# A change to a kernel

A Trainium2 kernel in raw Bass. Each change is traced through the code before it is run; then its result is given, and at the end why.

## The inputs

From the reference program:

~~~python
kernel_name = 'mk_cond_seq_d4_seqx_r4_a5e1bf'
~~~

The reference program's inputs, by name, type and shape:

~~~text
x: float32 [8, 512, 256]
cond_256: float32 [8, 64]
L0_cond_norm_w: float32 [256, 64]
L0_cond_up_w: float32 [2048, 256]
L0_cond_down_w: float32 [256, 1024]
L1_cond_Wd: float32 [128, 256]
L1_cond_bd: float32 [128]
L1_cond_Wu: float32 [256, 128]
L1_cond_bu: float32 [256]
L1_cond_Wdd: float32 [32768, 64]
L1_cond_bdd: float32 [32768]
L1_cond_Wdu: float32 [32768, 64]
L1_cond_bdu: float32 [32768]
L2_cond_attn_gamma_w: float32 [256, 64]
L2_cond_attn_beta_w: float32 [256, 64]
L2_cond_W_q: float32 [256, 256]
L2_cond_W_k: float32 [256, 256]
L2_cond_W_v: float32 [256, 256]
L2_cond_W_o: float32 [256, 256]
L2_cond_attn_alpha_w: float32 [256, 64]
L2_cond_ffn_gamma_w: float32 [256, 64]
L2_cond_ffn_beta_w: float32 [256, 64]
L2_cond_gate_w: float32 [1024, 256]
L2_cond_hidden_w: float32 [1024, 256]
L2_cond_out_w: float32 [256, 1024]
L2_cond_out_b: float32 [256]
L2_cond_ffn_alpha_w: float32 [256, 64]
L3_cond_weight: float32 [256]
L3_cond_bias: float32 [256]
L3_cond_lin_w: float32 [256, 64]
L3_cond_lin_b: float32 [256]
~~~

## The kernel

This version passes the check below. Parts that the changes do not touch are left out, as marked.

~~~python
from contextlib import ExitStack
import concourse.bass as bass
from concourse import mybir
F32 = mybir.dt.float32
F32R = mybir.dt.float32r
BF16 = mybir.dt.bfloat16
ACT = mybir.ActivationFunctionType
ALU = mybir.AluOpType
AX = mybir.AxisListType.X
P = 128
NB, L, D = 8, 512, 256
KD = D // P
# ... lines 13 to 16 left out
NH, DH = 16, 16
GH = 4
NG = NH // GH
KT = L // P
NT = NB * KT
SLOTS = 3
QROWS = SLOTS * DH
MPARTS = 2
SROWS = QROWS + MPARTS
HALF = P // 2
STORES = 2
LEAD = 7
BLK = 32
# ... lines 30 to 45 left out
def build(nc, x, xT, condT, cond_w, vec, up_wT, down_wT, gen_w, gen_base, gen_bias,
          wqT, wkT, wvT, woT, gate_wT, hid_wT, out_wT, outT):
    ctx = ExitStack()
    with ctx:
# ... lines 50 to 53 left out
        def pb(c, name, shape, dt=F32):
            names[0] += 1
            return c.enter_context(nc.psum_tensor(f"{name}_{names[0]}", shape, dt))
# ... lines 57 to 68 left out
        shared = sb(ctx, "shared", [P, NB * KT * D])
# ... lines 70 to 75 left out
        qo_dram = nc.dram_tensor("q_parts", [NB, NH, QROWS, L], F32, kind="Internal").ap()
        ko_dram = nc.dram_tensor("k_parts", [NB, NH, QROWS, L], F32, kind="Internal").ap()
        gen_dram = nc.dram_tensor("generated", [2, NB, P, 256], F32, kind="Internal").ap()
        den_dram = nc.dram_tensor("denominators", [NB, NH, L], F32, kind="Internal").ap()
        rec_dram = nc.dram_tensor("reciprocals", [NB, NH, L], F32, kind="Internal").ap()
        max_dram = nc.dram_tensor("maxima", [NB, NG, MPARTS, BLK, P // BLK, BLK], F32, kind="Internal").ap()
        all_stages(nc, ExitStack(), sb, pb, sem, x, xT, condT, cond_w, vec, up_wT, down_wT,
# ... lines 83 to 85 left out
def all_stages(nc, ctx, sb, pb, sem, x, xT, condT, cond_w, vec, up_wT, down_wT,
# ... lines 87 to 89 left out
    with ctx:
# ... lines 91 to 95 left out
        ssq = sb(ctx, "ssq", [P, NT])
        rms = sb(ctx, "rms", [P, NT])
        r0 = sb(ctx, "r0", [P, NT])
# ... lines 99 to 107 left out
        mx = [sb(ctx, f"mx{i}", [P, BLK]) for i in range(2)]
        mT = sb(ctx, "mT", [P, BLK])
        dens = sb(ctx, "dens", [P, NH * L // P])
# ... lines 111 to 141 left out
        vtmp = at("vtmp", [P, KT, D])
# ... lines 143 to 156 left out
        xtok = shared[:].rearrange("p (b t d) -> p b t d", b=NB, t=KT)
# ... lines 158 to 172 left out
        qring = at("qring", [P, NG, GH // 2, L], F32R)
        kring = at("kring", [P, NG, GH // 2, L], F32R)
        pbuf = [shared[:].rearrange("p (a k t) -> p a k t", a=GH, k=KT),
                at("pbuf1", [P, GH, KT, L])[:]]
        RING = NG * GH // 2 * L * 4
# ... lines 178 to 190 left out
        region(EARLY + 2 * RING, GH * KT * L * 4)
        ffn_hi[1] = at("ffn_hi1", [P, KD, L], F32R)
        ffn_lo[1] = at("ffn_lo1", [P, KD, L], F32R)
        p_hi = [at(f"p_hi{i}", [P, L], F32R) for i in range(4)]
        p_lo = [at(f"p_lo{i}", [P, L], F32R) for i in range(4)]
        sum_hi = at("sum_hi", [P, L], F32R)
        sum_lo = at("sum_lo", [P, L], F32R)
        silu = [shared[:, n * L:(n + 1) * L] for n in range(2)]
        p_f = shared[:, 2 * L:3 * L]
        xsum = shared[:, 3 * L:4 * L]
        rstd = shared[:, 4 * L:5 * L]
        d = shared[:, 5 * L:7 * L].rearrange("p (k t) -> p k t", k=KD)
        fsq = shared[:, 7 * L:9 * L].rearrange("p (k t) -> p k t", k=KD)
        region(EARLY + 2 * RING + GH * KT * L * 4, EARLY + LATE - (EARLY + 2 * RING + GH * KT * L * 4))
        vaug = at("vaug", [P, KT, NH, DH + 1])
        oaug = [at(f"oaug{i}", [P, L]) for i in range(2)]
        opk = at("opk", [P, KD, L])
        with ExitStack() as banks:
            gate_ps = pb(banks, "gate_ps", [P, FF])
            val_ps = pb(banks, "val_ps", [P, FF])
            qT_ps = pb(banks, "qT_ps", [P, KF, P], BF16)
# ... lines 212 to 222 stand in the diff
            "up0_loaded up1_loaded up2_loaded up3_loaded down_loaded norm_loaded small_loaded cond_zeroed cond_loaded xT0_loaded xT1_loaded x0_loaded xT_loaded x_loaded "
            "chunk0_loaded chunk1_loaded base_loaded consts up_hi up_lo down_abs wsum wq_chain down_q "
            "cond_ps cv cvx c3 sq_chain ssq r0sq r0 xs_f xs_hi xs gate_done gelu val_done h qchain q "
            "qT_ps qT down x1 x1T_ps x1T gen_zeroed gen_ps gen gen0_stored gen1_stored gen_loaded gend basev").split()}
        S = {n: sem(ctx, "b_" + n) for n in (
            "wv av_zeroed minus vaug_ones raw_hi raw_lo setup "
            "x1_hi x1_lo g_hi g_lo l1d_ps dn_f dn_hi dn_lo l1u_ps x2 sqa addA suma_ps lna rn "
            "t h h_hi h_lo qk_ps qk_hi qk_lo qk0_out qk1_out v_ps vtmp vaug "
            "mx_zeroed mx_ready mx_free mT m_hi m_lo max_out "
            "st_ready exp av_step oaug oden0_out oden1_out opk0_in opk1_in dens_in lnd rcp rec_out den_in on on_hi on_lo op_ps x3 "
            "sqf addF sumf_ps lnf rf").split()}
        ring = [sem(ctx, f"b_ring{g}_loaded") for g in range(NG)]
        mrow = [sem(ctx, f"b_mrow{g}_loaded") for g in range(NG)]
        F = {n: sem(ctx, "c_" + n) for n in (
            "w_hi w_lo t h gate_done silu hid_done pf p_hi p_lo out_step "
            "xb x4 added sum_hi sum_lo stat d sq ln rstd e fin stored").split()}
        block = ctx.enter_context(nc.Block())
        def up_cols(n):
            c = (n + 2) % 4 * 512
            return slice(c, c + 512)
# ... lines 243 to 246 left out
        def opening(step):
            order = [(j, i) for j in (-1, 0) for i in range(NH)]
# ... lines 249 to 254 left out
        def behind(j):
            return 2 if isinstance(j, int) and j == NB else 0
        def iterations(eng):
            for j in (1, 2):
                yield flags(j)
            with eng.Fori(3, NB - 1) as j:
                yield (j, True, True, True, True)
            for j in (NB - 1, NB):
                yield flags(j)
        def wait(eng, name, count):
            if not (isinstance(count, int) and count <= 0):
                eng.wait_ge(S[name], count)
        def wait_apart(eng, name, count, held):
            if isinstance(count, int):
                return wait(eng, name, count)
            value = eng.to_reg(count)
            eng.wait_ge(*held)
            eng.wait_ge(S[name], value)
        def one(ap, i):
            return ap[:, bass.ds(i, 1)]
        def x_of(b, k):
# ... lines 276 to 288 stand in the diff
                eng.wait_ge(S[f"opk{par}_in"], 128 * (f + 1))
            engine.tensor_tensor(opk[:], opk[:], hf[:], ALU.mult).then_inc(S["on"], 1)
        def low_heads(engine, eng, f):
            wait(eng, "on_hi", f + 1)
            engine.tensor_tensor(m_lo[:], opk[:], m_hi[:].bitcast(F32), ALU.subtract).then_inc(S["on_lo"], 1)
        ALL_SCORES = KT * NH * NB
        ALL_STEPS = 4 * NG * NB
        def batches(eng):
            yield 0, 0, True, False
            yield 1, 1, True, True
            with eng.Fori(1, NB // 2 - 1) as pair:
                for par in range(2):
                    yield 2 * pair + par, par, True, True
            yield NB - 2, 0, True, True
            yield NB - 1, 1, True, True
        stat = (av_ps, misc)
        halves = [(hh, slice(hh * L // 2, (hh + 1) * L // 2)) for hh in range(2)]
        def both(ap):
            return ap.unsqueeze(1).broadcast_to([P, KD, ap.shape[1]])
        def wait_ffn(eng, name, count):
            if not (isinstance(count, int) and count <= 0):
# ... lines 310 to 321 left out
        def _(sp):
# ... lines 323 to 340 left out
            for cc in range(2, NCHUNK):
                sp.wait_ge(A["gen_ps"], ROUNDS * (cc - 1))
                sp.dma_start(chunk[cc % 2][:], gen_w[cc]).then_inc(A[f"chunk{cc % 2}_loaded"], 16)
                if cc == 4:
                    sp.wait_ge(A["x1"], 2 * KT)
# ... lines 346 to 351 left out
            def load_ring(b, g):
                if isinstance(b, int) and b == 0:
                    sp.wait_ge(A["val_done"], NT)
                else:
                    wait_apart(sp, "st_ready", 2 * (NH * (b - 1) + GH * (g + 1)), (S["raw_lo"], 3))
                for par in range(2):
                    sp.wait_ge(S[f"qk{par}_out"], 16 * 2 * STORES * (b + 1))
                for dram, dst in ((qo_dram, qring), (ko_dram, kring)):
                    heads = dram[bass.ds(b, 1), g * GH:(g + 1) * GH, :, :].rearrange(
                        "a (c s) r q -> s (a r) c q", s=2)
                    for s in range(2):
                        sp.dma_start(dst[s * HALF:s * HALF + QROWS, g].bitcast(F32), heads[s]).then_inc(ring[g], 16)
            def store_max(b, g):
                wait(sp, "m_lo", NG * b + g + 1)
# ... lines 366 to 368 left out
            def load_max(b, g):
                wait(sp, "max_out", 16 * MPARTS * (NG * b + g + 1))
                rows = max_dram[bass.ds(b, 1), g].rearrange("a m (s r) n q -> (a m) s (r n q)", r=GH // 2 * KT)
                for s in range(2):
                    row = s * HALF + QROWS
                    sp.dma_start(qring[row:row + MPARTS, g].rearrange("m c q -> m (c q)").bitcast(F32), rows[:, s]) \
# ... lines 375 to 384 left out
            def store_heads(b, g):
                wait(sp, "oaug", NG * b + g + 1)
                if g == 0:
                    wait(sp, "on_lo", b)
                sp.dma_start(den_dram[bass.ds(b, 1), GH * g:GH * (g + 1), :].rearrange("a h q -> (a h) q"),
                             oaug[g % 2][DH:DH + 97:32, :]).then_inc(S[f"oden{g % 2}_out"], 16)
                for a in range(GH):
                    h = GH * g + a
                    sp.dma_start(opk[(h % 8) * DH:(h % 8 + 1) * DH, h // 8, :], oaug[g % 2][32 * a:32 * a + DH, :]) \
                        .then_inc(S[f"opk{g % 2}_in"], 16)
            def spread_sums(f, p):
                if p is not None:
# ... lines 397 to 403 left out
            def compact(dram, f):
                return dram[bass.ds(f, 1)].rearrange("a h (r c) -> (a h r) c", c=NH * L // P)
            def gather_sums(f):
                for half in range(2):
                    wait_apart(sp, f"oden{half}_out", 16 * NG // 2 * (f + 1), (S["raw_lo"], 3))
# ... lines 409 to 413 left out
            def key_units():
                sp.wait_ge(S["minus"], 1)
                for s in range(2):
                    for part in range(MPARTS):
                        row = s * HALF + QROWS + part
                        sp.dma_start(kring[row:row + 1].bitcast(F32), dens[0:HALF, :]).then_inc(S["setup"], 16)
            def step(j, has_a, has_p, has_b, has_f, i):
                b, p, f = j - 1, j, j - 2
                if i == 0 and has_b:
# ... lines 423 to 425 left out
                if i in (1, 5, 9) and has_b:
                    store_max(b, (i + 3) // 4)
                if i in (2, 6, 10) and has_b:
                    load_max(b, (i + 2) // 4)
                if 2 <= i < 6 and has_p:
# ... lines 431 to 437 left out
                if i == 7 and has_p:
                    load_ring(p, 0)
                    if isinstance(j, int) and j == 0:
                        key_units()
                if i == 7 and has_f:
                    spread_sums(f, p if has_p else None)
                if i == 7 and has_p:
                    load_ring(p, 1)
                if i == 10 and has_b:
                    store_heads(b, 0)
                if i == 11 and has_p:
                    load_ring(p, 2)
                if i == 11 and has_b:
                    store_heads(b, 1)
                if i == 13 and has_p:
                    store_max(p, 0)
                if i == 14 and has_p:
# ... lines 455 to 464 left out
            opening(step)(0, NH - 1)
            for turn in iterations(sp):
                for i in range(NH):
                    step(*turn, i)
                    if i in (2, 7, 10) and isinstance(turn[0], int) and turn[0] == NB:
                        load_ffn_weights((2, 7, 10).index(i))
            for i in range(NH):
# ... lines 472 to 483 left out
        def _(pool):
# ... lines 485 to 496 left out
            for m in mx:
# ... lines 498 to 500 left out
            def split_max(G, b, g):
                wait_apart(pool, "max_out", 16 * MPARTS * G, (S["mx_zeroed"], 2))
                wait_apart(pool, "mT", G + 1, (S["mx_zeroed"], 2))
                nc.gpsimd.tensor_copy(mparts[:, 0], mT[:]).then_inc(S["m_hi"], 1)
                wait_apart(pool, "m_hi", G + 1, (S["mx_zeroed"], 2))
                sub(mparts[:, 1], mT[:], mparts[:, 0].bitcast(F32)).then_inc(S["m_lo"], 1)
            def step(j, has_a, has_p, has_b, has_f, i):
                a, p, b, f = j + 1, j, j - 1, j - 2
                if i == 0 and has_p:
# ... lines 510 to 512 left out
                if isinstance(j, int) and j == 1 and i == 0:
                    pool.wait_ge(S["vaug_ones"], 1)
                if i < KT and has_b:
                    wait(pool, "vtmp", 2 * b + i // 2 + 1)
                    wait_apart(pool, "av_step", 4 * (NG * b - 1) + i + 1, (S["mx_zeroed"], 2))
                    nc.gpsimd.tensor_copy(vaug[:, i, :, 0:DH], vtmp[:, i].rearrange("p (h d) -> p h d", d=DH)) \
                        .then_inc(S["vaug"], 1)
                if i == 1 and has_a:
                    wait(pool, "g_hi", a + 1)
                    sub(g_lo[:], one(gen, a).rearrange("p a n -> p (a n)"), g_hi[:].bitcast(F32)) \
                        .then_inc(S["g_lo"], 1)
                if i == 5 and has_a:
                    wait(pool, "x1_hi", a + 1)
                    sub(m_lo[:], x_all(a), m_hi[:].bitcast(F32)).then_inc(S["x1_lo"], 1)
                if i == 8 and has_a:
                    wait(pool, "dn_hi", a + 1)
                    sub(dn_lo, tmp[:], dn_hi.bitcast(F32)).then_inc(S["dn_lo"], 1)
                if i == 9 and has_f:
                    normalise_heads(nc.gpsimd, pool, f)
                if i == 10 and has_f:
                    low_heads(nc.gpsimd, pool, f)
                if i == 12 and has_a:
                    wait(pool, "sqa", a + 1)
                    nc.gpsimd.tensor_tensor(tmp[:], hf[:, 0], hf[:, 1], ALU.add).then_inc(S["addA"], 1)
                if i == 14 and has_f:
                    wait(pool, "sqf", f + 1)
# ... lines 539 to 547 stand in the diff
                        wait_apart(pool, "addF", f + 1, (S["mx_zeroed"], 2))
                    for k in range(KD):
                        nc.gpsimd.tensor_tensor(hf[:, k], x_of(a, k), rn[:], ALU.mult).then_inc(S["t"], 1)
            for n, w in enumerate("qko"):
                wait(pool, "raw_hi", n + 1)
                sub(w_lo[w][:].rearrange("p k n -> p (k n)"), shared[:, n * 512:(n + 1) * 512],
                    w_hi[w][:].rearrange("p k n -> p (k n)").bitcast(F32)).then_inc(S["raw_lo"], 1)
            opening(step)(0, NH - 1)
            pool.wait_ge(A["down"], NT)
            nc.gpsimd.memset(vaug[:], 1.0).then_inc(S["vaug_ones"], 1)
            for turn in iterations(pool):
                for i in range(NH):
                    step(*turn, i)
            for i in range(NH):
                step(*ending, i)
        @block.scalar
        def _(act):
            act.dma_start(condw[:, 0], cond_w[0]).then_inc(A["norm_loaded"], 16)
            act.wait_ge(A["cond_zeroed"], 1)
            act.dma_start(cond_diag[0:C, 0, :], condT).then_inc(A["cond_loaded"], 16)
            act.dma_start(cond_diag[C:2 * C, 1, :], condT).then_inc(A["cond_loaded"], 16)
# ... lines 569 to 577 left out
            def squares(n0, n1):
                for n in range(n0, n1):
                    if n:
                        act.wait_ge(A["sq_chain"], n)
                    nc.scalar.activation(sq[:], xtok[:, n // KT, n % KT], ACT.Square,
# ... lines 583 to 597 left out
            squares(0, KT)
            roots(0, KT)
# ... lines 600 to 608 left out
            def evac_qT(n):
                act.wait_ge(A["qT_ps"], n + 1)
                if not (isinstance(n, int) and n == 0):
# ... lines 612 to 618 left out
            def store_round(cc, r):
                act.wait_ge(A["gen_ps"], ROUNDS * cc + r + 1)
                if not (isinstance(cc, int) and cc == 0):
# ... lines 622 to 630 left out
                act.wait_ge(wload, 64)
                for w in names:
                    n = "qko".index(w)
                    nc.scalar.activation(w_hi[w][:].rearrange("p k n -> p (k n)"), raw[:, n * 512:(n + 1) * 512],
                                         ACT.Copy).then_inc(S["raw_hi"], 1)
            def copy(out, in_):
                return nc.scalar.activation(out, in_, ACT.Copy)
            def evac_heads(b, g):
                wait(act, "av_step", 4 * (NG * b + g + 1))
                wait(act, f"opk{g % 2}_in", 64 * (2 * b + g // 2))
                wait(act, f"oden{g % 2}_out", 16 * (2 * b + g // 2))
                copy(oaug[g % 2][:], av_ps[:]).then_inc(S["oaug"], 1)
            def log_mean(out, ps, ready, count, name):
                wait(act, ready, count)
                nc.scalar.activation(out, ps, ACT.Ln, bias=eps6[:]).then_inc(S[name], 1)
            def root(out, count, ln_name, name):
                wait_apart(act, ln_name, count, (S["raw_hi"], 3))
                nc.scalar.activation(out, out, ACT.Exp, scale=-0.5).then_inc(S[name], 1)
            def inverse_root(f):
                log_mean(one(gen, f).rearrange("p a n -> p (a n)"), misc[:], "sumf_ps", f + 1, "lnf")
# ... lines 651 to 662 stand in the diff
                    if m == 0:
                        wait(act, "l1u_ps", KD * (p + 1))
                    wait(act, f"qk{m % 2}_out", 16 * STORES * (2 * p + m // 2))
                    copy(stage[m % 2][:, 0], misc[:]).then_inc(S["qk_hi"], 1)
                if i == 5 and has_a:
                    wait(act, "qk_ps", 4 * a)
                    copy(m_hi[:], x_all(a)).then_inc(S["x1_hi"], 1)
                if i in (6, 7) and has_p:
                    u = i - 6
                    wait(act, "v_ps", 2 * p + u + 1)
                    wait(act, "vaug", KT * p)
                    copy(vtmp[:, 2 * u:2 * u + 2].rearrange("p t n -> p (t n)"), misc[:]).then_inc(S["vtmp"], 1)
                if i == 8 and has_a:
                    wait(act, "l1d_ps", a + 1)
                    nc.scalar.activation(tmp[:], misc[:], ACT.Relu, bias=vecs[:, V_BD, 0:1]) \
                        .then_inc(S["dn_f"], 1)
                    wait(act, "dn_f", a + 1)
                    if has_p:
                        wait(act, "qk0_out", 16 * STORES * 2 * (p + 1))
                    copy(dn_hi, tmp[:]).then_inc(S["dn_hi"], 1)
                if i == 10 + behind(j) and has_f:
                    wait(act, "on", f + 1)
                    copy(m_hi[:], opk[:]).then_inc(S["on_hi"], 1)
                if i == 14 and isinstance(j, int) and j < 1:
                    nc.scalar.preload_act_table_set("natural_log_exp_and_others")
                if i == 14 and has_a:
                    log_mean(rn[:], misc[:], "suma_ps", a + 1, "lna")
                if i == 15 and has_f and not behind(j):
                    inverse_root(f)
                if has_b:
                    h = NH * b + i
                    g = i // GH
                    if i % GH == 0:
                        wait(act, "av_step", 4 * (NG * b + g - 1))
                    if isinstance(b, int) and b == 0 and i == 0:
                        wait(act, "raw_lo", 3)
                    for half in range(2):
# ... lines 700 to 705 stand in the diff
                    wait_apart(act, "lnd", f + 1, (S["raw_hi"], 3))
                    nc.scalar.activation(dens[:], dens[:], ACT.Exp, scale=-1.0).then_inc(S["rcp"], 1)
                if i == 0 and has_p:
                    for k in range(KD):
                        wait(act, "h", KD * p + k + 1)
                        copy(m_hi[:, k], hf[:, k]).then_inc(S["h_hi"], 1)
                if i == 1 and has_a:
                    act.wait_ge(A["gend"], a + 1 if isinstance(a, int) else NB)
                    wait(act, "l1u_ps", 2 * a)
                    copy(g_hi[:], one(gen, a).rearrange("p a n -> p (a n)")).then_inc(S["g_hi"], 1)
                if i == 14 and has_a:
                    root(rn[:], a + 1, "lna", "rn")
                if i == 11 and has_a:
                    if has_f:
                        wait(act, "on", f + 1)
                    wait_apart(act, "x2", KD * (a + 1), (S["raw_hi"], 3))
                    nc.scalar.activation(hf[:], x_all(a), ACT.Square).then_inc(S["sqa"], 1)
                if i == 13 + behind(j) and has_f:
                    wait(act, "x3", KD * (f + 1))
                    if has_a:
# ... lines 726 to 729 left out
                if i in (7, 11, 15) and has_b:
                    evac_heads(b, i // 4 - 1)
            upto = opening(step)
            for i in range(NB // 2):
                first, last = i == 0, i == NB // 2 - 1
                for c in range(2):
                    for t in range(KT):
# ... lines 737 to 742 left out
                        if not first or u >= 3:
                            evac_x1T(n - 3, (2 * i + (u - 3) // KT) if u >= 3 else 2 * i - 1, (t - 3) % KT)
# ... lines 745 to 757 left out
                        if first and u == 2:
                            act.wait_ge(A["x_loaded"], 16 * (NB - 1))
                            squares(KT, 4 * KT)
                        if first and u == 3:
                            squares(4 * KT, NT)
                            roots(KT, NT)
# ... lines 764 to 771 left out
            evac_qT(NT - 2)
            evac_x1T(NT - 3, NB - 1, 1)
            upto(0, 6)
            evac_qT(NT - 1)
            evac_x1T(NT - 2, NB - 1, 2)
            upto(0, 8)
            evac_x1T(NT - 1, NB - 1, 3)
            upto(0, NH - 1)
            for turn in iterations(act):
                for i in range(NH):
                    step(*turn, i)
            for b, par, makes, ends in batches(act):
                for f in range(KF):
                    n = KF * b + f
                    if makes:
                        wait_ffn(act, "gate_done", n + 1)
                        wait_ffn(act, "pf", n - 1)
                        nc.scalar.activation(silu[f % 2], fgate_ps[f % 2], ACT.Silu).then_inc(F["silu"], 1)
                    if isinstance(b, int) and (b, f) in ACT_LAST:
                        if ACT_LAST[b, f] in (5, 15):
                            nc.scalar.preload_act_table_set("natural_log_exp_and_others")
# ... lines 793 to 799 left out
                        wait_ffn(act, "d", b)
                        nc.scalar.activation(fsq, d, ACT.Square).then_inc(F["sq"], 1)
                    if makes:
                        wait_ffn(act, "pf", n + 1)
                        wait_ffn(act, "out_step", n - 3)
                        nc.scalar.activation(p_hi[f % 4][:], p_f, ACT.Copy).then_inc(F["p_hi"], 1)
                    if f == 2 and makes:
                        for k in range(KD):
                            wait_ffn(act, "t", KD * b + k + 1)
                            nc.scalar.activation(x_of(b, k), x_of(b, k), ACT.Identity,
                                                 bias=afob[:, k, bass.ds(b, 1)]).then_inc(F["xb"], 1)
                    if f == 5 and ends:
                        if not (isinstance(b, int) and b == 1):
                            nc.scalar.preload_act_table_set("natural_log_exp_and_others")
                        wait_ffn(act, "stat", 2 * b)
                        nc.scalar.activation(rstd, av_ps[:], ACT.Ln, bias=eps5[:]).then_inc(F["ln"], 1)
                        wait_ffn(act, "ln", b)
                        nc.scalar.activation(rstd, rstd, ACT.Exp, scale=-0.5).then_inc(F["rstd"], 1)
                    if f == 7 and ends:
                        wait_ffn(act, "e", b)
# ... lines 820 to 829 stand in the diff
                wait_ffn(act, "ln", NB + hh)
                nc.scalar.activation(rstd[:, cs], rstd[:, cs], ACT.Exp, scale=-0.5).then_inc(F["rstd"], 1)
            for hh, cs in halves:
                wait_ffn(act, "e", NB + hh)
                for k in range(KD):
                    nc.scalar.activation(xres[:, NB - 1, k, cs], d[:, k, cs], ACT.Identity, scale=w2[:, k:k + 1],
                                         bias=c3[:, k, NB - 1:NB]).then_inc(F["fin"], 1)
        @block.vector
        def _(dve):
            def scaled_x(b):
                if isinstance(b, int):
                    if b < 2:
                        dve.wait_ge(A[f"xT{b}_loaded"], 16)
                    else:
                        dve.wait_ge(A["xT_loaded"], 16 * (NB - 2))
                if not (isinstance(b, int) and b == 0):
                    dve.wait_ge(A["xs_hi"], b)
                    dve.wait_ge(A["xs"], b)
                for k in range(KD):
                    ins = nc.vector.tensor_scalar(
# ... lines 850 to 852 left out
            def low_x(b, par):
                dve.wait_ge(A["xs_hi"], b + 1)
                if not (isinstance(b, int) and b < 2):
# ... lines 856 to 863 left out
            for n in range(4):
# ... lines 865 to 869 left out
                if n == 1:
                    dve.wait_ge(A["r0sq"], 1)
                    nc.vector.reciprocal(r0[:, 0:KT], rms[:, 0:KT]).then_inc(A["r0"], 1)
            dve.wait_ge(A["down_loaded"], 16)
            nc.vector.tensor_reduce(wabs[:], down_raw, AX, ALU.add, apply_absolute_value=True) \
# ... lines 875 to 902 left out
                for k in range(KD):
                    dve.wait_ge(A["c3"], 2 + k)
                    nc.vector.tensor_scalar(c3[:, k], c3[:, k], vecs[:, V_B, k:k + 1], None, ALU.add)
            def residual(n, b, t):
                dve.wait_ge(A["down"], n + 1)
                if not (isinstance(n, int) and n == 0):
                    dve.wait_ge(A["x1T_ps"], n)
                nc.vector.scalar_tensor_tensor(
                    out=x1[:], in0=y_ps[:, 0:D], scalar=deq[:, t:t + 1],
                    in1=xtok[:, bass.ds(b, 1), t].rearrange("p a d -> p (a d)"),
                    op0=ALU.mult, op1=ALU.add).then_inc(A["x1"], 1)
            def generated(b):
                if b == 0:
                    dve.wait_ge(A["gen_loaded"], 32)
                nc.vector.scalar_tensor_tensor(out=gen[:, b], in0=gen[:, b], scalar=0.1, in1=base[:],
                                               op0=ALU.mult, op1=ALU.add).then_inc(A["gend"], 1)
            def turn_max(G, g):
                wait(dve, "mx_free", 16 * (G + 1))
                wait(dve, "m_lo", G)
                wait(dve, "mT", G)
# ... lines 923 to 938 stand in the diff
                    nc.vector.tensor_tensor(stage[m % 2][:, 1], misc[:], stage[m % 2][:, 0].bitcast(F32),
                                            ALU.subtract).then_inc(S["qk_lo"], 1)
                if i in (10, 11) and has_a:
                    k = i - 10
                    wait(dve, "l1u_ps", KD * a + k + 1)
                    nc.vector.scalar_tensor_tensor(out=x_of(a, k), in0=misc[:],
                                                   scalar=vecs[:, V_BU, k:k + 1], in1=x_of(a, k),
                                                   op0=ALU.add, op1=ALU.add).then_inc(S["x2"], 1)
                if i - behind(j) in (12, 13) and has_f:
                    k = i - behind(j) - 12
                    wait(dve, "op_ps", KD * f + k + 1)
# ... lines 950 to 959 stand in the diff
                first, last = i == 0, i == NB // 2 - 1
                for c in range(2):
                    for t in range(KT):
                        u = 4 * c + t
                        n = 8 * i + u
                        if not first or u >= 2:
                            m = u - 2
                            residual(n - 2, (2 * i + m // KT) if m >= 0 else 2 * i - 1, m % KT)
                        if n in DVE_PLAN:
                            upto(*DVE_PLAN[n])
                        dve.wait_ge(A["val_done"], n + 1)
                        dve.wait_ge(A["gelu"], n + 1)
                        dve.wait_ge(A["r0"], 1 if first and u < 4 else 2)
                        nc.vector.scalar_tensor_tensor(out=h[:], in0=val_ps[:], scalar=r0[:, bass.ds(n, 1)],
                                                       in1=gelu[:], op0=ALU.mult, op1=ALU.mult) \
                            .then_inc(A["h"], 1)
                        dve.wait_ge(A["h"], n + 1)
                        nc.vector.tensor_reduce(amax[:], h[:], AX, ALU.max, apply_absolute_value=True) \
                            .then_inc(A["qchain"], 1)
                        dve.wait_ge(A["qchain"], 5 * n + 1)
# ... lines 980 to 997 left out
                        if first and u == 3:
                            dve.wait_ge(A["r0sq"], 2)
                            nc.vector.reciprocal(r0[:, KT:NT], rms[:, KT:NT]).then_inc(A["r0"], 1)
# ... lines 1001 to 1006 left out
            residual(NT - 2, NB - 1, 2)
            upto(0, 9)
            residual(NT - 1, NB - 1, 3)
            upto(0, NH - 1)
            dve.wait_ge(A["x1T"], NT)
# ... lines 1012 to 1032 left out
            def split_weights(n):
                src, hi, lo = piece(*PIECES[n])
                if n < 4:
                    wait(dve, "st_ready", 2 * (NH * (NB - 1) + GH * 2))
                else:
                    wait(dve, "st_ready", 2 * NH * NB)
# ... lines 1039 to 1042 left out
            for turn in iterations(dve):
                for i in range(NH):
                    step(*turn, i)
                    if isinstance(turn[0], int) and turn[0] == NB:
                        if 9 <= i < 13:
                            split_weights(i - 9)
                        if i == 13:
                            wait(dve, "st_ready", 2 * (NH * (NB - 1) + GH * 3))
                            wait(dve, "vaug", KT * NB)
# ... lines 1052 to 1056 left out
            for b, par, makes, ends in batches(dve):
                for f in range(KF):
                    n = KF * b + f
                    if isinstance(b, int) and (b, f) in DVE_LAST:
# ... lines 1061 to 1097 left out
                    if f in (2, 4, 5) and not (isinstance(b, int) and b == NB - 1):
# ... lines 1099 to 1122 left out
        def _(pe):
# ... lines 1124 to 1143 left out
            def up(ps, col, par, t, split=None):
                for half in range(2):
                    if split is not None:
                        pe.wait_ge(A["up_lo"], split + half)
                    o = col + half * 512
# ... lines 1149 to 1155 left out
            def down(n):
                pe.wait_ge(A["qT"], n + 1)
                if not (isinstance(n, int) and n == 0):
# ... lines 1159 to 1162 left out
            def transpose_q(n):
                pe.wait_ge(A["q"], n + 1)
                if not (isinstance(n, int) and n == 0):
# ... lines 1166 to 1169 left out
            def transpose_x1(n):
                pe.wait_ge(A["x1"], n + 1)
                if not (isinstance(n, int) and n == 0):
# ... lines 1173 to 1176 left out
            def generate(cc, r, c):
                if r == 0:
                    pe.wait_ge(A[f"chunk{c}_loaded"], 16 * (cc // 2 + 1))
                if isinstance(cc, int) and cc == 0 and r == 0:
                    pe.wait_ge(A["wq_chain"], 1)
                else:
                    pe.wait_ge(A["gen"], ROUNDS * cc + r)
                for ct in range(4):
                    ins = nc.tensor.matmul(gen_ps[32 * ct:32 * ct + 2 * NB, :],
                                           cond_diag[:].rearrange("p a b -> p (a b)"), chunk[c][:, 4 * r + ct],
                                           start=True, stop=True)
                ins.then_inc(A["gen_ps"], 1)
            free = []
            def take_misc(name_after, count_after):
                for use in free:
                    wait(pe, *use)
                free[:] = [(name_after, count_after)]
            def product(out, stat, mov, ks):
                steps = [(k, s, m) for k in ks for s, m in hi_lo_passes(stat, mov)]
                for n, (k, s, m) in enumerate(steps):
                    ins = nc.tensor.matmul(out, s(k), m(k), start=n == 0, stop=n == len(steps) - 1)
                return ins
            def cut(t, c0, n):
                return lambda k: t[:, k, c0:c0 + n]
            moving = (cut(m_hi, 0, L), cut(m_lo, 0, L))
            def mean_square(f):
# ... lines 1203 to 1213 stand in the diff
                a, p, b, f = j + 1, j, j - 1, j - 2
                if i == 0 and not isinstance(j, int):
                    free[:] = [("lnf", j - 2)]
                elif i == 0 and j == NB - 1:
                    free[:] = [("lnf", j - 2)]
                if isinstance(j, int) and (j, i) == (-1, 7):
                    pe.wait_ge(A["gen"], ROUNDS * NCHUNK)
                if isinstance(j, int) and (j, i) == (0, 1):
                    wait(pe, "raw_lo", 3)
# ... lines 1223 to 1236 stand in the diff
                if has_b and i % GH == 0:
                    pe.wait_ge(mrow[i // GH], 32 * (b + 1))
                has_av = (has_b and i >= GH) or (has_f and i < GH)
                def weigh_values():
                    vb, vg = (b, i // GH - 1) if i >= GH else (f, NG - 1)
                    kt = i % GH
                    G = NG * vb + vg
                    if kt == 0:
                        wait(pe, "exp", 2 * GH * (G + 1))
                        wait(pe, "oaug", G)
                    if vg == 0:
                        wait(pe, "vaug", KT * vb + kt + 1)
                    for c in range(GH):
                        ins = nc.tensor.matmul(av_ps[32 * c:32 * c + DH + 1, :], vaug[:, kt, GH * vg + c, :],
                                               pbuf[vg % 2][:, c, kt, :], start=kt == 0, stop=kt == KT - 1)
                    ins.then_inc(S["av_step"], 1)
                for half in range(2):
                    if has_b:
                        wait(pe, "exp", 2 * (NH * b + i) + half - 1)
                    for kt in (2 * half, 2 * half + 1):
                        if has_b:
                            g, r = i // GH, i % 2 * HALF
# ... lines 1259 to 1266 stand in the diff
                        weigh_values()
                if 1 <= i < 5 and has_p:
                    m = i - 1
                    take_misc("qk_lo", 4 * p + m + 1)
                    n = "qk"[m // 2]
                    o = (m % 2) * P
                    wait(pe, "h_hi", KD * (p + 1))
                    for k in range(KD):
                        for w in (w_lo[n], w_hi[n]):
                            nc.tensor.matmul(misc[:], w[:, k, o:o + P], m_hi[:, k],
                                             start=k == 0 and w is w_lo[n], stop=False)
                    wait(pe, "h_lo", KD * (p + 1))
                    for k in range(KD):
                        ins = nc.tensor.matmul(misc[:], w_hi[n][:, k, o:o + P], m_lo[:, k],
                                               start=False, stop=k == KD - 1)
                    ins.then_inc(S["qk_ps"], 1)
                if i in (5, 6) and has_p:
                    take_misc("vtmp", 2 * p + i - 5 + 1)
                    for t in range(2):
                        kt = 2 * (i - 5) + t
                        for k in range(KD):
                            ins = nc.tensor.matmul(misc[:, t * D:(t + 1) * D], hf[:, k, kt * P:(kt + 1) * P],
# ... lines 1289 to 1317 left out
            for i in range(NB // 2):
                first = i == 0
                for c in range(2):
                    for t in range(KT):
# ... lines 1322 to 1350 left out
            down(NT - 2)
            upto(0, 6)
            transpose_q(NT - 1)
            transpose_x1(NT - 2)
            upto(0, 9)
            down(NT - 1)
            transpose_x1(NT - 1)
            upto(0, NH - 1)
            for turn in iterations(pe):
                for i in range(NH):
# ... lines 1361 to 1366 left out
            def gate(b, f, rows):
                n = KF * b + f
                if isinstance(b, int) and n == 0:
                    wait(pe, "mx_free", ALL_SCORES)
# ... lines 1371 to 1374 left out
                ffn_product(fgate_ps[f % 2], (lambda k: gate_hi[:, k, f * P:(f + 1) * P],
# ... lines 1376 to 1380 left out
            for i in range(GH):
                step(*ending, i)
            wait(pe, "exp", 2 * NH * NB)
            for b, par, makes, ends in batches(pe):
                rows = (lambda k: ffn_hi[par][:, k], lambda k: ffn_lo[par][:, k])
                for f in range(KF):
                    n = KF * b + f
                    if makes and not (isinstance(b, int) and n < 2):
                        gate(b, f, rows)
                    if isinstance(b, int) and (b, f) == (0, 2):
                        mean_square(NB - 2)
                    if isinstance(b, int) and (b, f) in PE_LAST:
# ... lines 1393 to 1399 left out
                    if makes and f >= 2 or ends and f < 2:
                        g = (f - 2) % KF
                        wait_ffn(pe, "p_lo", n - 1)
                        if isinstance(b, int) and b == 0 and g in (0, KF // 2):
# ... lines 1404 to 1412 left out
                    if f in (2, 5) and ends:
                        if isinstance(b, int) and b == 1:
                            wait(pe, "oaug", NG * NB)
# ... lines 1416 to 1470 left out
~~~

## The check

Each version is built for the chip and then run in the instruction-level simulator with its race detector on. The run must end, and the outputs must be finite and agree with the reference within bounds. A version can fail by a data race, a semaphore race, a deadlock, NaN or inf, wrong values, a read of memory that it has not written, or a refusal by the build. The simulator fills memory that was never written with NaN and refuses most reads of bytes that still belong to an earlier tile. The race detector takes semaphore waits and drains, with what follows from them, as order. Queue order serves between TensorE's matmuls and transposes, except in the row-tile case below; on another engine it does not order a compute instruction's write after an earlier compute instruction's read, whatever the distance. It also counts as data races, when nothing orders them, two engines on one PSUM bank and 32-partition quadrant, reads included; two matmuls from different row tiles of one tiling mode into one bank and quadrant; and two Pool instructions in which different Q7 cores both read or both write the same 16 partitions, the cores being counted from each operand's start partition. A wait on an engine's compute instruction covers its earlier compute instructions. Most reads of SBUF or PSUM bytes last written under another tensor's name are refused, padding included.

## Change 1, to the kernel above

~~~diff
--- before.py
+++ after.py
@@ -212,11 +212,12 @@
             y_ps = pb(banks, "y_ps", [P, D + D])
             x1T_ps = pb(banks, "x1T_ps", [P, KD, 2 * P])
             gen_ps = pb(banks, "gen_ps", [P, 512])
-        mx_ps = [pb(ctx, f"mx_ps{i}", [P, L]) for i in range(2)]
+        mx_ps = pb(ctx, "mx_ps", [P, 2, L])
         st_ps = [pb(ctx, f"st_ps{i}", [P, 2, L]) for i in range(2)]
         av_ps = pb(ctx, "av_ps", [P, L])
         misc = pb(ctx, "misc_ps", [P, L])
-        fgate_ps = [mx_ps[n][:] for n in range(2)]
+        fgate_ps = [mx_ps[:, n] for n in range(2)]
+        wide_ps = [mx_ps, st_ps[0]]
         fhid_ps = [st_ps[n][:, 0] for n in range(2)]
         fout_ps = [st_ps[n][:, 1] for n in range(2)]
         A = {n: sem(ctx, "a_" + n) for n in (
@@ -276,13 +277,18 @@
             return one(xres, b)[:, :, k].rearrange("p a t -> p (a t)")
         def x_all(b):
             return one(xres, b).rearrange("p a k t -> p (a k) t")
-        def head_of(j, i):
-            return (j - 1, i + LEAD) if i + LEAD < NH else (j, i + LEAD - NH)
-        def has_max(i, has_p, has_b):
-            return has_b if i + LEAD < NH else has_p
-        def split_group(i):
-            h = (i + LEAD) % NH
-            return h // GH if h % GH == GH - 1 else None
+        def heads_of(j, i, has_p, has_b):
+            if isinstance(j, int) and j == 0:
+                return [(0, i + LEAD - NH)] if 0 <= i + LEAD - NH < GH else []
+            if isinstance(j, int) and j == 1 and GH + 2 * i < LEAD + i:
+                return [(0, GH + 2 * i), (0, GH + 2 * i + 1)]
+            if i + LEAD < NH:
+                return [(j - 1, i + LEAD)] if has_b else []
+            return [(j, i + LEAD - NH)] if has_p else []
+        def is_wide(j):
+            return isinstance(j, int) and j == 0
+        def groups_of(heads):
+            return [(mb, h // GH) for mb, h in heads if h % GH == GH - 1]
         def normalise_heads(engine, eng, f):
             wait(eng, "den_in", 32 * (f + 1))
             for par in range(2):
@@ -539,9 +545,8 @@
                     if has_a:
                         wait(pool, "suma_ps", a + 1)
                     nc.gpsimd.tensor_tensor(tmp[:], hf[:, 0], hf[:, 1], ALU.add).then_inc(S["addF"], 1)
-                if has_max(i, has_p, has_b) and split_group(i) is not None:
-                    mb, h = head_of(j, i)
-                    split_max(NG * mb + split_group(i), mb, split_group(i))
+                for mb, g in groups_of(heads_of(j, i, has_p, has_b)):
+                    split_max(NG * mb + g, mb, g)
                 if i == NH - 1 and has_a:
                     wait_apart(pool, "rn", a + 1, (S["mx_zeroed"], 2))
                     if has_f:
@@ -651,12 +656,15 @@
                 root(one(gen, f).rearrange("p a n -> p (a n)"), f + 1, "lnf", "rf")
             def step(j, has_a, has_p, has_b, has_f, i):
                 a, p, b, f = j + 1, j, j - 1, j - 2
-                if i == 0 and has_p:
+                def scale_rows():
                     for k in range(KD):
                         wait(act, "t", KD * p + k + 1)
                         nc.scalar.activation(hf[:, k], hf[:, k], ACT.Identity,
                                              scale=cv[:, C_GA, k, bass.ds(p, 1)],
                                              bias=cv[:, C_BA, k, bass.ds(p, 1)]).then_inc(S["h"], 1)
+                opens = isinstance(j, int) and j == 1
+                if i == 0 and has_p and not opens:
+                    scale_rows()
                 if 2 <= i < 6 and has_p:
                     m = i - 2
                     wait(act, "qk_ps", 4 * p + m + 1)
@@ -700,6 +708,8 @@
                         wait(act, "st_ready", 2 * h + half + 1)
                         nc.scalar.activation(pbuf[g % 2][:, i % GH, 2 * half:2 * half + 2], st_ps[half][:],
                                              ACT.Exp, scale=float(DH) ** -0.5).then_inc(S["exp"], 1)
+                if i == 0 and has_p and opens:
+                    scale_rows()
                 if i == 5 and has_f:
                     wait_apart(act, "dens_in", 16 * (f + 1), (S["raw_hi"], 3))
                     nc.scalar.activation(dens[:], dens[:], ACT.Ln).then_inc(S["lnd"], 1)
@@ -820,10 +830,10 @@
                         for k in range(KD):
                             nc.scalar.activation(x_of(b - 1, k), d[:, k], ACT.Identity, scale=w2[:, k:k + 1],
                                                  bias=c3[:, k, bass.ds(b - 1, 1)]).then_inc(F["fin"], 1)
+            nc.scalar.preload_act_table_set("natural_log_exp_and_others")
             for hh, cs in halves:
                 wait_ffn(act, "d", NB + hh)
                 nc.scalar.activation(fsq[:, :, cs], d[:, :, cs], ACT.Square).then_inc(F["sq"], 1)
-            nc.scalar.preload_act_table_set("natural_log_exp_and_others")
             for hh, cs in halves:
                 wait_ffn(act, "stat", 2 * NB + 1 + hh)
                 nc.scalar.activation(rstd[:, cs], stat[hh][:, cs], ACT.Ln, bias=eps5[:]).then_inc(F["ln"], 1)
@@ -923,16 +933,23 @@
                 nc.vector.transpose(mT[:], mx[g % 2][:]).then_inc(S["mT"], 1)
             def step(j, has_a, has_p, has_b, has_f, i):
                 a, p, b, f = j + 1, j, j - 1, j - 2
-                def take_maxima(tiles):
-                    if has_max(i, has_p, has_b):
-                        mb, h = head_of(j, i)
-                        for qt in tiles:
-                            wait(dve, "mx_ready", KT * (NH * mb + h) + qt + 1)
-                            col = (h % 2 * (GH // 2) + h % GH // 2) * KT + qt
-                            nc.vector.tensor_reduce(mx[h // GH % 2][:, col:col + 1], mx_ps[qt % 2][:], AX,
+                heads = heads_of(j, i, has_p, has_b)
+                maxima = [(mb, h, qt) for mb, h in heads for qt in range(KT)]
+                def take_maxima(some):
+                    for mb, h, qt in some:
+                        n = KT * (NH * mb + h) + qt
+                        col = (h % 2 * (GH // 2) + h % GH // 2) * KT + qt
+                        if is_wide(j):
+                            if qt % 2:
+                                wait(dve, "mx_ready", n + 1)
+                                nc.vector.tensor_reduce(mx[0][:, col - 1:col + 1], wide_ps[n // 2 % 2][:], AX,
+                                                        ALU.max).then_inc(S["mx_free"], 2)
+                        else:
+                            wait(dve, "mx_ready", n + 1)
+                            nc.vector.tensor_reduce(mx[h // GH % 2][:, col:col + 1], mx_ps[:, qt % 2], AX,
                                                     ALU.max).then_inc(S["mx_free"], 1)
-                early = 1 if i in (1, 2, 10) else 2
-                take_maxima(range(early))
+                early = 1 if i in (1, 2, 10) and not is_wide(j) else 2
+                take_maxima(maxima[:early])
                 if 2 <= i < 6 and has_p:
                     m = i - 2
                     wait(dve, "qk_hi", 4 * p + m + 1)
@@ -950,10 +967,9 @@
                     nc.vector.scalar_tensor_tensor(out=x_of(f, k), in0=misc[:],
                                                    scalar=cv[:, C_AA, k, bass.ds(f, 1)], in1=x_of(f, k),
                                                    op0=ALU.mult, op1=ALU.add).then_inc(S["x3"], 1)
-                take_maxima(range(early, KT))
-                if has_max(i, has_p, has_b) and split_group(i) is not None:
-                    mb, h = head_of(j, i)
-                    turn_max(NG * mb + split_group(i), split_group(i))
+                take_maxima(maxima[early:])
+                for mb, g in groups_of(heads):
+                    turn_max(NG * mb + g, g)
             upto = opening(step)
             dve.wait_ge(S["mx_zeroed"], 2)
             for i in range(NB // 2):
@@ -1203,11 +1219,16 @@
                 take_misc("lnf", f + 1)
                 wait(pe, "addF", f + 1)
                 nc.tensor.matmul(misc[:], mean_w[:], tmp[:], start=True, stop=True).then_inc(S["sumf_ps"], 1)
-            def max_scores(mb, h, qt):
+            def max_scores(mb, h, qt, wide):
                 n = KT * (NH * mb + h) + qt
-                wait(pe, "mx_free", n - 1)
                 r = h % 2 * HALF
-                nc.tensor.matmul(mx_ps[qt % 2][:], qring[r:r + QROWS, h // GH, h % GH // 2, qt * P:(qt + 1) * P],
+                if wide:
+                    wait(pe, "mx_free", n // 2 * 2 - 2)
+                    out = wide_ps[n // 2 % 2][:, qt % 2]
+                else:
+                    wait(pe, "mx_free", n - 1)
+                    out = mx_ps[:, qt % 2]
+                nc.tensor.matmul(out, qring[r:r + QROWS, h // GH, h % GH // 2, qt * P:(qt + 1) * P],
                                  kring[r:r + QROWS, h // GH, h % GH // 2, :], start=True, stop=True) \
                     .then_inc(S["mx_ready"], 1)
             def step(j, has_a, has_p, has_b, has_f, i):
@@ -1223,14 +1244,15 @@
                     pe.wait_ge(S["wv"], 1)
                 if isinstance(j, int) and (j, i) == (0, NH - LEAD):
                     pe.wait_ge(A["gelu"], NT)
+                    pe.wait_ge(A["h"], NT)
                 if isinstance(j, int) and (j, i) == (1, 0):
                     pe.wait_ge(S["setup"], 16 * 2 * MPARTS)
                     pe.wait_ge(S["av_zeroed"], 1)
-                    pe.wait_ge(A["h"], NT)
+                    wait(pe, "mx_free", KT * GH)
                     pe.wait_ge(A["qT"], NT)
                     pe.wait_ge(A["x1"], NT)
-                if has_max(i, has_p, has_b):
-                    mb, h = head_of(j, i)
+                heads = heads_of(j, i, has_p, has_b)
+                for mb, h in heads:
                     mg = h // GH
                     if h % GH == 0 or (isinstance(j, int) and j == 0 and i == NH - LEAD):
                         pe.wait_ge(ring[mg], 64 * (mb + 1))
@@ -1259,8 +1281,8 @@
                             ins = nc.tensor.matmul(st_ps[half][:, kt % 2],
                                                    kring[r:r + SROWS, g, i % GH // 2, kt * P:(kt + 1) * P],
                                                    qring[r:r + SROWS, g, i % GH // 2, :], start=True, stop=True)
-                        if has_max(i, has_p, has_b):
-                            max_scores(mb, h, kt)
+                        for m in range(kt * len(heads), (kt + 1) * len(heads)):
+                            max_scores(*heads[m // KT], m % KT, is_wide(j))
                     if has_b:
                         ins.then_inc(S["st_ready"], 1)
                     if half == 0 and has_av:
~~~

### Trace

1. The diff by hunk.
   - PSUM: two `mx_ps` tensors become one `[P, 2, L]`. `fgate_ps` becomes views of it, and `wide_ps = [mx_ps, st_ps[0]]` is new.
   - Schedule: `heads_of`, `is_wide` and `groups_of` replace `head_of`, `has_max` and `split_group`.
   - Pool: `split_max` follows `groups_of`.
   - ACT: at j = 1, i = 0 `scale_rows` moves behind the exps. The table preload moves ahead of the last squares.
   - DVE: `take_maxima` works on a list. At j = 0 it reduces two banks at once and adds 2 to `mx_free`.
   - PE: `max_scores` gets a wide form, the `A["h"]` wait moves to (0, 9), (1, 0) gains `mx_free` ≥ 16, and the tile loop handles several heads.

2. Head schedule by hand. With LEAD = 7, j = 0 gives heads 0 to 3 at i = 9 to 12 and none at 13 to 15. At j = 1, `4+2i < 7+i` holds for i = 0, 1, 2, giving heads (4,5), (6,7), (8,9). Then i = 3 gives head 10, i = 8 gives head 15, and i = 9 gives head 0 of batch 1. Every head appears once, in ascending order. A middle trip (j a register) gives (j-1, i+7) up to i = 8, then (j, i-9), as before. At j = -1 both flags should be false, so the list is empty.

3. Tile order on PE. For two heads, kt covers m = 2kt and 2kt+1, with head `m // 4` and tile `m % 4`: 4.0, 4.1, 4.2, 4.3, 5.0 and so on. DVE's `maxima` list is in the same order. `ins` stays bound to the score matmul, because `max_scores` does not rebind it, so `st_ready` still counts scores.

4. PSUM aliasing. `up_cols` spans 2048 columns, so FF is taken as 1024. The opening tensors are then gate (banks 0, 1), val (2, 3), qT (4), y (5), x1T (6) and gen (7). The later ones are mx (0, 1), st0 (2, 3), st1 (4, 5), av (6) and misc (7). Does the wide form hit a live bank? At j = 0 it writes banks 0 to 3. Gate's reader is gelu, covered by `A["gelu"] ≥ NT`. Val's reader is the DVE product that increments `A["h"]`, covered by the new `pe.wait_ge(A["h"], NT)` at (0, 9). The y bank, which `down(NT - 1)` still needs, is untouched. This closes.

5. Can the moved `A["h"]` wait block? PE has already run `transpose_q(NT - 1)`, which waits for `A["q"]` of tile NT-1, and that follows h of the same tile. The wait is already met.

6. Wide counts. Tiles n = 0..3 wait for -2 or 0, which `wait` skips. Tiles 4 and 5 write `mx_ps` again and wait for 2, which is pair 0 read. Tiles 6 and 7 write st0 and wait for 4. The last tiles, 14 and 15, wait for 12, meaning pair 5 (tiles 10, 11), st0's previous user, is read. DVE reads pair `n // 2 % 2` after `mx_ready ≥ n+1` with n odd, covering both matmuls. The total is 8 × 2 = 16, matching `turn_max`'s `16 * (G + 1)`. The full total stays KT·NH·NB = 512 = `ALL_SCORES`.

7. Row tiles. Even heads sit at row 0 and odd heads at row 64. Could an even head's matmul and an odd head's meet in one bank? Each reuse of a bank waits for DVE's read of the former tile, in both the wide and the narrow form. At (1, 0) st0 is rewritten after `wait(pe, "mx_free", 16)`, and tile 16 into bank 0 needs 15. No pair is unordered.

8. The wide reduce. Input `[P, 2, L]` over X gives `[P, 2]`, and the output is `mx[0][:, col-1:col+1]`. For qt = 1 or 3 the columns are adjacent, and heads 0 to 3 all belong to `mx[0]`. The engine may read PSUM across banks; ACT's exp already reads both banks of an `st_ps` tensor. The increment of 2 is new on a compute instruction. The Trainium skill's overview says compute semaphores increment by 1, but no printed line shows a builder check refusing another immediate, so this remains a small doubt.

9. Reuse of `mx` on DVE, where queue order does not order a write after a read. Group 2 (head 8, at (1, 2)) rewrites `mx[0]`, read by the transpose of group 0. `turn_max(1)` runs at the end of (1, 1) and waits for `mT ≥ 1`. No pair of heads straddles a group, since 7 closes its pair. Closed by that wait.

10. Maxima hand-off. Group 1 now ends at (1, 1), one step later. SP calls `store_max(0, 1)` at i = 1 and `load_max(0, 1)` at i = 2, and PE needs `mrow[1]` only at i = 4. Pool's split at (1, 1) comes after `g_lo`, which needs `g_hi` from ACT at (1, 1), behind exps fed by PE (1, 1). PE there needs DVE's reads and ACT's exps of (1, 0), and DVE's `turn_max(1)` needs `m_lo ≥ 1`, made at (0, 12). No cycle. Group 2 ends at i = 4 (store at 5) and group 3 at i = 8 (store at 9). Rings 1 and 2 are loaded by SP at (0, 7) and (0, 11), ahead of heads 4 and 8.

11. DVE against misc at (1, 2). `early` is 1, then DVE waits for `qk_hi`, which ACT makes from `qk_ps` of PE step 1. PE step 1 finishes once DVE step 1 has read heads 6 and 7. PE step 2 stalls on `mx_free` meanwhile, which nothing in that chain needs. At (0, 10) the wide form needs `mx_free` ≤ 4, already met by step 9's reads, so PE does not depend on DVE's later half.

12. ACT reorder at (1, 0). Order becomes exps, `scale_rows`, then the `m_hi` copies that wait for `h`. PE's first need for `h_hi` is step 1, after its scores. Do the scores of (1, 0) need h? They need `mrow[0]`, `ring[1]`, setup, `av_zeroed`, `mx_free`, `A["qT"]` and `A["x1"]`; mrow[0] comes from (0, 12) to (0, 14). Pool's step-0 lines are partly left out, but nothing in PE (1, 0) printed waits on them.

13. The preload. Square now runs with the ln/exp set, as the Square at i = 11 of the main steps already does after the same preload. Values are unchanged.

14. Names. `fgate_ps[n]` is already an AP and is used without `[:]`, and `wide_ps` holds tensors, indexed. Bytes are read under the name that wrote them. Any use of `mx_ps[...]` in left-out lines cannot be checked.

15. Weighing. No fault follows from the printed lines. The riskiest access is the wide matmul into banks 2 and 3, closed by `A["h"] ≥ NT` on entry and `mx_free ≥ 16` on exit. The remaining doubt is a build refusal of the increment of 2. The forecast is a pass.

Verdict before the run: it passes the check (chance of passing: 85 in 100).

### Result

The version passed the check. It also gave the right result on a Trainium2 chip.

## Why change 1 passed

A near version failed with a data race:

~~~text
PsumBankConflict: PSUM bank conflict (core 0): DVE READ(mx_ps_41) and the earlier PE WRITE(mx_ps_41) both use PSUM bank 0, partitions 0-31, and nothing orders them: the earlier instruction is PE instruction #1567 and engine DVE is only synchronized with PE instructions through #1558.
Prior Instruction I-7979 :  PE Matmult wait:S[b_mx_free]>=43 out=[dt.float32@mx_ps_41_set:[[1024, 128], [1, 512]]] in=[dt.float32r@kring_96_set+264704:[[4096, 48], [1, 512]], dt.float32r@qring_95_set+264704:[[4096, 48], [1, 128]]] start_tensor_calc=True stop_tensor_calc=True tile_size=(64, 128) tile_position=(64, 0)  update:S[b_mx_ready]++1
[cut]
~~~

From that version to this one:

~~~diff
--- before.py
+++ after.py
@@ -281,5 +281,5 @@
             if isinstance(j, int) and j == 0:
                 return [(0, i + LEAD - NH)] if 0 <= i + LEAD - NH < GH else []
-            if isinstance(j, int) and j == 1 and GH + 2 * i < LEAD + i + 1:
+            if isinstance(j, int) and j == 1 and GH + 2 * i < LEAD + i:
                 return [(0, GH + 2 * i), (0, GH + 2 * i + 1)]
             if i + LEAD < NH:
~~~

The easiest place to break is the seam in `heads_of` at j = 1, where two heads a step hand over to one. `GH + 2 * i < LEAD + i` holds for i = 0, 1, 2 and gives heads 4 to 9. At i = 3 the fallback gives `i + LEAD` = 10, so each head comes once and in order.

The code's rule is that `mx_ready` and `mx_free` carry absolute counts, `n = KT * (NH * mb + h) + qt`. They protect a bank only if each n is issued once, in order.

With `+ 1`, i = 3 also pairs, giving heads 10 and 11, and i = 4 then gives head 11 again. The message fits: `mx_free>=43` is n - 1 for n = 44, head 11 tile 0, and `tile_position=(64, 0)` with bank 0 agrees. After the first issue 48 tiles are written and may all be read, so both the PE wait of 43 and the DVE wait of 45 are already met on the second. DVE then reads bank 0, still for head 11 tile 2 of the first issue, with nothing tying it to PE #1567, as it is synchronised only through #1558. That #1567 is the second issue is likely; the message does not say so.

The skill's PSUM page makes a TensorE write beside a VectorE read in one bank and quadrant a hardware error. The near version on a chip: not run.

The trace in hindsight. The forecast was right. Step 2 decided it, by evaluating the pairing condition and finding every head once in ascending order; steps 3, 6 and 7 carried that into tile order and counts. Recounted: 8 wide reduces give 16, the last wide wait is 12, tile 16 needs 15, and the total is 512. Step 8's doubt about an increment of 2 is settled: the version built, passed and gave the right result on the chip. Step 4 inferred FF and the bank layout from partly printed lines. Steps 5, 12 and 14 touched left-out lines (the `A["q"]` increment, the load of `mrow[0]`, Pool's step 0 and other uses of `mx_ps`).

To carry over. When a schedule switches from two items a step to one and its semaphore waits use absolute item numbers, evaluate the boundary condition on both sides of the switch and list every item: a repeated one finds its waits already met.
